# A change to a kernel

A Trainium2 kernel in raw Bass. Each change is traced through the code before it is run; then its result is given, and at the end why.

## The inputs

From the reference program:

~~~python
kernel_name = 'mk_prb_d4_jaxref_r8_0833a0'
~~~

The reference program's inputs, by name, type and shape:

~~~text
L0_attn_X: float32 [8, 256, 256]
L0_attn_Wq: float32 [256, 256]
L0_attn_bq: float32 [256]
L0_attn_Wk: float32 [256, 256]
L0_attn_bk: float32 [256]
L0_attn_Wv: float32 [256, 256]
L0_attn_bv: float32 [256]
L0_attn_Wo: float32 [256, 256]
L0_attn_bo: float32 [256]
L0_ffn_Wg: float32 [16, 256]
L0_ffn_W1: float32 [16, 176, 256]
L0_ffn_W3: float32 [16, 176, 256]
L0_ffn_W2: float32 [16, 256, 176]
L0_ffn_Ws1: float32 [352, 256]
L0_ffn_Ws3: float32 [352, 256]
L0_ffn_Ws2: float32 [256, 352]
L1_attn_Wq: float32 [256, 2048]
L1_attn_Wk: float32 [256, 512]
L1_attn_Wv: float32 [256, 512]
L1_attn_Wo: float32 [2048, 256]
L1_ffn_w_gate_up: float32 [2048, 256]
L1_ffn_w_down: float32 [256, 1024]
L2_attn_Wq: float32 [256, 256]
L2_attn_Wk: float32 [256, 256]
L2_attn_Wv: float32 [256, 256]
L2_attn_Wo: float32 [256, 256]
L2_attn_norm_w: float32 [256]
L2_ffn_norm_w: float32 [256]
L2_ffn_gate_w: float32 [32, 256]
L2_ffn_w13: float32 [32, 256, 256]
L2_ffn_w2: float32 [32, 128, 256]
L2_ffn_shared_gate_w: float32 [256, 128]
L2_ffn_shared_up_w: float32 [256, 128]
L2_ffn_shared_down_w: float32 [128, 256]
L3_attn_Wq: float32 [256, 256]
L3_attn_bq: float32 [256]
L3_attn_Wk: float32 [256, 256]
L3_attn_bk: float32 [256]
L3_attn_Wv: float32 [256, 256]
L3_attn_bv: float32 [256]
L3_attn_Wo: float32 [256, 256]
L3_attn_bo: float32 [256]
L3_ffn_router_w: float32 [64, 256]
L3_ffn_router_bias: float32 [64]
L3_ffn_gate_w: float32 [64, 64, 256]
L3_ffn_up_w: float32 [64, 64, 256]
L3_ffn_down_w: float32 [64, 256, 64]
L3_ffn_sh_gate_w: float32 [2, 256, 256]
L3_ffn_sh_up_w: float32 [2, 256, 256]
L3_ffn_sh_down_w: float32 [2, 256, 256]
~~~

## The kernel

This version passes the check below. Parts that the changes do not touch are left out, as marked.

~~~python
from contextlib import ExitStack
import numpy as np
import concourse.bass as bass
from concourse import mybir
STAGES = "0a,0f,1a,1f,2a,2f,3a,3f".split(",")
ALU = mybir.AluOpType
ACT = mybir.ActivationFunctionType
F32 = mybir.dt.float32
BF16 = mybir.dt.bfloat16
F32R = mybir.dt.float32r
I32 = mybir.dt.int32
AX_X = mybir.AxisListType.X
P = 128
D = 256
KD = D // P
SEQ = 256
NB = 8
TOK = NB * SEQ
NT = TOK // P
QT = SEQ // P
# ... lines 21 to 23 left out
SMALL = ("wq", "wk", "wv", "wo", "bq", "bk", "bv", "bo")
CONSTS = ("ident", "cmask", "cmask01", "before", "ones")
class Chain:
    def __init__(self, eng, sem, base=0):
        self.eng, self.sem, self.base, self.count = eng, sem, base, 0
# ... lines 29 to 32 left out
class Space:
    def __init__(self, nc, ctx, name):
        self.nc, self.ctx, self.name = nc, ctx, name
        self.sems = []
        ctx.callback(self.close)
    def sb(self, name, shape, dtype=F32):
        return self.ctx.enter_context(self.nc.sbuf_tensor(f"{self.name}_{name}", shape, dtype))
    def ps(self, name, shape, dtype=F32):
        return self.ctx.enter_context(self.nc.psum_tensor(f"{self.name}_{name}", shape, dtype))
    def sem(self, name):
        self.sems.append(self.nc.alloc_semaphore(name=f"{self.name}_{name}"))
        return self.sems[-1]
    def close(self):
# ... lines 46 to 63 stand in the diff
def store_all(nc, sp, out, const):
# ... lines 65 to 67 left out
        def _(sync):
            sync.dma_start(out.rearrange("b (s p) d -> p (b s) d", p=P), const["x"][:, :, :]).then_inc(stored, 16)
            sync.wait_ge(stored, 16)
def normalize(nc, name, src, const, xn, xT, eps, rms, w_dram=None, add_src=False):
    with ExitStack() as ctx:
        sp = Space(nc, ctx, name)
# ... lines 74 to 91 left out
        with nc.Block() as block:
            if w_dram is not None:
                @block.sync
                def _(sync):
                    sync.dma_start(wcol[:, :], w_dram).then_inc(w_in, 16)
# ... lines 97 to 126 left out
            def _(pe):
                for t in range(NT):
                    pe.wait_ge(xn_ready, t + 1)
                    if t >= 2:
                        pe.wait_ge(copied, t - 1)
                    for k in range(KD):
                        last = nc.tensor.transpose(pT[t % 2][:, k, :], xn[:, t, k * P:(k + 1) * P], ident[:, :])
                    last.then_inc(turned, 1)
            @block.scalar
            def _(act):
# ... lines 137 to 141 left out
                for t in range(NT):
# ... lines 143 to 146 left out
                    else:
                        for k in range(KD):
                            last = nc.scalar.activation(xT[:, k, t * P:(t + 1) * P], pT[t % 2][:, k, :],
                                                        ACT.Copy, scale=wcol[:, k:k + 1])
# ... lines 151 to 165 stand in the diff
        sp = Space(nc, ctx, name)
# ... lines 167 to 197 left out
        shifted = sp.sem("shifted")
# ... lines 199 to 205 stand in the diff
            gsel = sp.sb("gsel", [P, NT, GR])
            geq = sp.sb("geq", [P, NT, GR])
        if blocks:
# ... lines 209 to 211 left out
        with nc.Block() as block:
            @block.sync
            def _(sync):
                sync.dma_start(w[:, :, :], w_dram).then_inc(w_in, 16)
                sync.dma_start(order[:, :], const["order_dram"][:, 0:E]).then_inc(w_in, 16)
                sync.dma_start(count_up[:, :], const["count_up_dram"]).then_inc(w_in, 16)
# ... lines 218 to 228 stand in the diff
                for t in range(NT):
                    for k in range(KD):
                        last = nc.tensor.matmul(plog[t // per][:, t % per, :], xT[:, k, t * P:(t + 1) * P], w[:, k, :],
                                                start=(k == 0), stop=(k == KD - 1))
                last.then_inc(logits, 1)
                pe.wait_ge(chosen, 1)
                for i in range(banks):
                    nc.tensor.matmul(prank[i][:, :, :], const["before"][:, :], sel[:, i * per:(i + 1) * per, :],
                                     start=True, stop=True)
                    last = nc.tensor.matmul(ptot[i][:, :, :], const["ones"][:, :], sel[:, i * per:(i + 1) * per, :],
                                            start=True, stop=True)
                last.then_inc(ranked, 1)
            @block.scalar
            def _(act):
                act.wait_ge(shifted, 1)
                nc.scalar.activation(ex[:, :, :], ex[:, :, :], ACT.Exp).then_inc(exped, 1)
            @block.vector
            def _(dve):
# ... lines 247 to 315 left out
                ch.link(nc.vector.scalar_tensor_tensor(out=pos[:, :, :],
                                                       in0=begins_at.unsqueeze(1).broadcast_to([P, NT, E]), scalar=unit,
                                                       in1=pos[:, :, :], op0=ALU.mult, op1=ALU.add))
                for j in range(K):
# ... lines 320 to 326 stand in the diff
                                                           in1=where[:, :, :], op0=ALU.mult, op1=ALU.add))
                ch.link(nc.vector.tensor_copy(slot[:, :, :], where[:, :, :]))
# ... lines 329 to 341 left out
                if blocks:
                    table, n = blocks
# ... lines 344 to 346 left out
                    ch.link(nc.vector.tensor_reduce(owner[:, :], passed[:, :, :], AX_X, ALU.add))
# ... lines 348 to 354 stand in the diff
    N = len(work)
    routed = [n for n, b in enumerate(work) if b[0] == "routed"]
# ... lines 357 to 363 stand in the diff
        xgT = [sp.sb(f"xgT{i}", [P, KD, P]) for i in range(2)]
        gate = [sp.sb(f"gate{i}", [P, I]) for i in range(2)]
# ... lines 366 to 368 left out
        yg = [sp.sb(f"yg{i}", [P, D]) for i in range(GR)]
        wcol = sp.sb("wcol", [P, KD])
        pX = [sp.ps(f"pX{i}", [P, KD, P]) for i in range(2)]
        pG = [sp.ps(f"pG{i}", [P, 512]) for i in range(2)]
# ... lines 373 to 379 stand in the diff
        xT_ready = sp.sem("xT_ready")
# ... lines 381 to 388 left out
        combined = sp.sem("combined")
        ident = const["ident"]
        def after(eng, sem, value):
            if value > 0:
                eng.wait_ge(sem, value)
        with nc.Block() as block:
            @block.sync
# ... lines 396 to 401 stand in the diff
                            sync.wait_ge(x_turned, routed[r - XR] + 1)
                        b = work[routed[r]][1]
                        sync.dma_start(xs[r % XR][:, :], xg[b * P:(b + 1) * P, :]).then_inc(x_in[r % XR], 16)
                    if r >= 6:
                        q = r - 6
# ... lines 407 to 415 stand in the diff
                    nc.gpsimd.indirect_dma_start(out=yg[i % GR][:, :], out_offset=None, in_=y[0:len(routed) * P, :],
                                                 in_offset=bass.IndirectOffsetOnAxis(ap=slot[:, t, j:j + 1], axis=0)
                                                 ).then_inc(g_in[i % GR], 16)
            @block.tensor
            def _(pe):
# ... lines 421 to 429 left out
                def turn_x(n):
                    after(pe, xT_ready, n - 1)
                    if work[n][0] == "routed":
                        r = turn[n]
                        pe.wait_ge(x_in[r % XR], 16 * (r // XR + 1))
                        rows = xs[r % XR][:, :]
                    else:
                        rows = xn[:, work[n][1], :]
# ... lines 438 to 507 left out
            def _(dve):
# ... lines 509 to 514 left out
                def add_shared(n):
# ... lines 516 to 519 left out
                    nc.vector.tensor_tensor(const["x"][:, t, :], const["x"][:, t, :], pY[n % 2][:, :],
                                            ALU.add).then_inc(shared_read, 1)
# ... lines 522 to 537 left out
                for i, (t, j) in enumerate(gathers):
                    dve.wait_ge(g_in[i % GR], 16 * (i // GR + 1))
                    after(dve, combined, i - 3)
                    nc.vector.scalar_tensor_tensor(out=const["x"][:, t, :], in0=yg[i % GR][:, :],
                                                   scalar=wt[:, t, j:j + 1], in1=const["x"][:, t, :],
# ... lines 543 to 549 stand in the diff
    NX = extra[0].shape[2] if extra else 0
    G = 3 if extra else 2
    TH = HALF // P
    with ExitStack() as ctx:
        sp = Space(nc, ctx, name)
# ... lines 555 to 579 left out
        zeroed = sp.sem("zeroed")
# ... lines 581 to 587 left out
        fex_done = sp.sem("fex_done")
# ... lines 589 to 594 stand in the diff
            at = [(half * HALF + g * GRP, GRP) for g in range(2)]
            return at + ([(TOK, NX)] if extra else [])
        x_pieces = [(xT, 0, GRP), (xT, GRP, GRP)] + ([(extra[0], TOK, NX)] if extra else []) + \
            [(xT, HALF, GRP), (xT, HALF + GRP, GRP)]
        def pieces(eng, body):
            whole = n_pieces // 2 - (0 if odd else 1)
            with eng.Fori(0, whole) as i:
                body(2 * i, 0, i, True)
                body(2 * i + 1, 1, i, True)
            if odd:
                body(n_pieces - 1, 0, n_pieces // 2, False)
            else:
                body(n_pieces - 2, 0, whole, True)
                body(n_pieces - 1, 1, whole, False)
        with nc.Block() as block:
            @block.sync
            def _(sync):
# ... lines 612 to 614 left out
                for half in range(2):
                    done = half * n_pieces
                    for buf in range(2):
# ... lines 618 to 626 stand in the diff
                                sync.wait_ge(w_used, 2 * i + (done + buf - 1))
                                load(2 * i + buf, buf)
                    if odd:
                        sync.wait_ge(w_used, done + n_pieces - 2)
                        load(n_pieces - 1, 0)
            @block.tensor
            def _(pe):
                def piece(half, p, buf, turn):
# ... lines 635 to 680 left out
                for half in range(2):
                    pe.wait_ge(added, half * (TH // 2))
# ... lines 683 to 694 left out
                    if extra:
                        pe.wait_ge(w_used, (half + 1) * n_pieces)
# ... lines 697 to 699 left out
                        for t in range(TH):
                            at = half * HALF + t * P
                            nc.tensor.matmul(pout[t // 2][:, t % 2, :], extra[1][:, at:at + P], fex[0:NX, :],
                                             start=False, stop=False, skip_group_check=True)
                    for i in range(TH // 2):
# ... lines 705 to 714 stand in the diff
                    def piece(half, p, buf, turn):
                        pool.wait_ge(w_in[buf], turn * 16 + 16 * (half * per_buf[buf] + 1))
                        pool.wait_ge(c_done, p * G + G * (half * n_pieces + 1 + (half and buf == 0 and odd)))
                        nc.gpsimd.tensor_tensor(spread[buf][0:R, :], w[buf][0:R, KD * 2 * P + D:KD * 2 * P + D + P],
                                                const["ones"][0:R, :], ALU.mult).then_inc(spread_ready, 1)
                    for half in range(2):
                        with pool.Fori(0, n_pieces // 2) as i:
                            for buf in range(2):
                                piece(half, 2 * i + buf, buf, i)
                        if odd:
                            piece(half, n_pieces - 1, 0, n_pieces // 2)
            @block.scalar
            def _(act):
# ... lines 728 to 730 left out
                act.sem_inc(silu_done, 1)
                for xs, at, width in x_pieces:
                    src = xs[:, :, at:at + width] if xs is xT else xs[:, :, :]
                    nc.scalar.activation(xh[:, :, at:at + width], src, ACT.Copy).then_inc(xh_ready, 1)
                for half in range(2):
# ... lines 736 to 743 left out
                    if half:
                        act.wait_ge(w_used, n_pieces)
# ... lines 746 to 751 left out
            def _(dve):
# ... lines 753 to 756 left out
                nc.vector.memset(zero[:, :], 0.0).then_inc(zeroed, 1)
                dve.sem_inc(prod_done, 1)
                if cT is not None:
                    dve.sem_inc(hid_done, 1)
                for i, (xs, at, width) in enumerate(x_pieces):
                    dve.wait_ge(xh_ready, i + 1)
# ... lines 763 to 773 stand in the diff
                            to = prod if cT is not None else hid[g]
                            last = nc.vector.tensor_tensor(to[:, 0:width], gate[g % 2][:, 0:width], pu[:, 0:width],
                                                           ALU.mult)
                            last.then_inc(prod_done, 1)
                            if cT is not None:
                                dve.wait_ge(prod_done, m + 2)
                                dve.wait_ge(c_done, m + (2 * G + 1))
                                nc.vector.tensor_tensor(hid[g][:, 0:width], prod[:, 0:width], pc[:, 0:width],
                                                        ALU.mult).then_inc(hid_done, 1)
# ... lines 783 to 804 stand in the diff
        pair = sp.sb("pair", [P, S2])
        xs = [sp.sb(f"xs{i}", [P, D]) for i in range(XR)]
        xgT = [sp.sb(f"xgT{i}", [P, KD, P]) for i in range(2)]
        gate = [sp.sb(f"gate{i}", [P, 2, S2]) for i in range(2)]
# ... lines 809 to 815 stand in the diff
        py = [sp.ps(f"py{i}", [P, 512]) for i in range(2)]
# ... lines 817 to 824 stand in the diff
        g_done = sp.sem("g_done")
        u_done = sp.sem("u_done")
        masked = sp.sem("masked")
        hid_ready = sp.sem("hid_ready")
# ... lines 829 to 835 stand in the diff
                eng.wait_ge(sem, value)
        def cols(buf):
            return buf[:, 0:2 * S2].rearrange("p (j s) -> p j s", j=2)
        with nc.Block() as block:
            @block.sync
            def _(sync):
                sync.dma_start(pair[:, :], a["slot_pair"]).then_inc(pair_in, 16)
                for q in range(SCH + 4):
                    if q < SCH:
# ... lines 845 to 865 stand in the diff
                    after(pe, xT_ready, q - 1)
                    pe.wait_ge(x_in[q % XR], 16 * (q // XR + 1))
# ... lines 868 to 870 left out
                def hidden(q):
                    pe.wait_ge(xT_ready, q + 1)
                    pe.wait_ge(w_in[q % NW], 32 * (q // NW + 1))
# ... lines 874 to 897 left out
            def _(act):
# ... lines 899 to 906 left out
                def copy_y(q):
                    act.wait_ge(y_done, q + 1)
                    after(act, y_out[q % YR], 16 * (q // YR))
                    nc.scalar.activation(ys[q % YR][:, :], py[q % 2][:, 0:D], ACT.Copy).then_inc(y_read, 1)
# ... lines 911 to 918 left out
            def _(dve):
                for i in range(2):
                    nc.vector.memset(hid[i][:, :], 0.0).then_inc(zeroed, 1)
                dve.wait_ge(zeroed, 2)
                dve.wait_ge(pair_in, 16)
                for q in range(SCH):
# ... lines 925 to 930 left out
                    dve.wait_ge(u_done, q + 1)
# ... lines 932 to 943 stand in the diff
SC = P + SEQ
AHEAD = 4
# ... lines 946 to 952 stand in the diff
        bq = sp.sb("bq", [P, KD])
# ... lines 954 to 956 left out
        heads = sp.sb("heads", [P, HC])
        bkh = sp.sb("bkh", [P, HS])
        xb = sp.sb("xb", [P, KD, SEQ])
# ... lines 960 to 974 left out
        xb_ready = sp.sem("xb_ready")
# ... lines 976 to 995 left out
        added = sp.sem("added")
        ident, ones, cmask = const["ident"], const["ones"], const["cmask"]
        spans = ((0, P), (P, SC))
        def batches(eng, run):
            with eng.Fori(0, NB - 1) as b:
                run(b, True)
            run(NB - 1, False)
        with nc.Block() as block:
            @block.sync
            def _(sync):
                for n in ("wq", "wk", "wv", "wo"):
# ... lines 1007 to 1019 stand in the diff
                    pool.wait_ge(inv_ready, b * HS + (h + 1))
                    for t, (lo, hi) in enumerate(spans):
                        rows = s[:, h % SLOTS, lo:hi]
                        last = nc.gpsimd.tensor_tensor(rows, rows, rinv[:, h, t:t + 1].broadcast_to([P, hi - lo]),
                                                       ALU.mult)
                    last.then_inc(scaled, 1)
# ... lines 1026 to 1039 stand in the diff
                    pe.wait_ge(xb_ready, b + 1)
                    for n, bank, done in (("wk", 1, k_done), ("wq", 0, q_done)):
                        for c in range(KD):
                            to = ring[bank + c] if n == "wk" else ring[bank]
                            at = 0 if n == "wk" else c * SEQ
# ... lines 1045 to 1055 left out
                def scores(b, h):
                    if h >= 4:
                        pe.wait_ge(s_read, b * HS + (h - 3))
# ... lines 1059 to 1132 left out
                def run(b, more):
                    for h in range(AHEAD):
                        exps(b, h)
                    for h in range(HS):
                        if h % 2 == 0:
                            act.wait_ge(turned, b * HS + (h + 1 + SLOTS))
                            nc.scalar.activation(pT[0][:, :], ppT[0][:, 0:SC], ACT.Copy).then_inc(even_copied, 1)
                        if h + AHEAD < HS:
                            exps(b, h + AHEAD)
                    if more:
                        load_qk(b + 1)
# ... lines 1144 to 1148 left out
            def _(dve):
# ... lines 1150 to 1172 left out
                def run(b, more):
# ... lines 1174 to 1190 left out
                    nc.vector.tensor_tensor(const["x"][:, bass.ds(2 * b, QT), :], const["x"][:, bass.ds(2 * b, QT), :],
                                            pend[:, :].rearrange("p (t d) -> p t d", t=QT), ALU.add).then_inc(added, 1)
                dve.sem_inc(odd_copied, 1)
                dve.sem_inc(o_ready, 1)
                dve.sem_inc(added, 1)
                dve.sem_inc(turned, SLOTS)
# ... lines 1197 to 1207 left out
                    inverse(0, h)
# ... lines 1209 to 1215 stand in the diff
        cm = sp.sb("cm", [P, SC])
        xb = sp.sb("xb", [P, KD, SEQ])
# ... lines 1218 to 1235 left out
        xb_ready = sp.sem("xb_ready")
# ... lines 1237 to 1251 left out
        with nc.Block() as block:
            @block.sync
            def _(sync):
# ... lines 1255 to 1268 stand in the diff
                    pe.wait_ge(xb_ready, b + 1)
# ... lines 1270 to 1283 left out
                            last = nc.tensor.matmul(pv[:, t, :], xb[:, c, t * P:(t + 1) * P], wts["wv"][:, c, :],
                                                    start=(c == 0), stop=(c == KD - 1))
# ... lines 1286 to 1372 left out
        sp = Space(nc, ctx, name)
# ... lines 1374 to 1377 left out
        added = sp.sem("added")
        with nc.Block() as block:
            @block.sync
            def _(sync):
                sync.dma_start(w[:, :, :], w_dram).then_inc(w_in, 16)
            @block.tensor
            def _(pe):
                pe.wait_ge(w_in, 16)
                for i in range(NT // 2):
                    if i >= 4:
                        pe.wait_ge(added, i - 3)
                    for t in (2 * i, 2 * i + 1):
                        for k in range(KD):
                            last = nc.tensor.matmul(po[i % 4][:, t % 2, :], xT[:, k, t * P:(t + 1) * P], w[:, k, :],
                                                    start=(k == 0), stop=(k == KD - 1))
                    last.then_inc(done, 1)
            @block.vector
            def _(dve):
                for i in range(NT // 2):
                    dve.wait_ge(done, i + 1)
                    nc.vector.tensor_tensor(const["x"][:, 2 * i:2 * i + 2, :], const["x"][:, 2 * i:2 * i + 2, :],
                                            po[i % 4][:, :, :], ALU.add).then_inc(added, 1)
HQ = 16
HKV = 4
GQ = HQ // HKV
HB = GQ + 1
EH = 128
NBLK = 2 * HB * QT
NTT = NBLK // 4
def attention_mixed(nc, name, const, xT, w):
    scale = float(EH) ** -0.5
    with ExitStack() as ctx:
        sp = Space(nc, ctx, name)
        wq = sp.sb("wq", [P, KD, HKV, GQ * EH])
        wk = sp.sb("wk", [P, KD, HKV * EH])
        wv = sp.sb("wv", [P, KD, HKV * EH])
# ... lines 1414 to 1417 left out
        xb = sp.sb("xb", [P, KD, SEQ])
# ... lines 1419 to 1449 left out
        xb_ready = sp.sem("xb_ready")
# ... lines 1451 to 1483 left out
        added = sp.sem("added")
# ... lines 1485 to 1497 left out
        with nc.Block() as block:
            @block.sync
            def _(sync):
                sync.dma_start(wk[:, :, :], w["wk"]).then_inc(w_in, 16)
                sync.dma_start(wv[:, :, :], w["wv"]).then_inc(w_in, 16)
                sync.dma_start(wq[:, :, :, :], w["wq"]).then_inc(w_in, 16)
                for to, n in ((cos, "cos"), (sin, "sin"), (decay, "decay"), (wo, "wo")):
                    sync.dma_start(to[:, :, :], w[n]).then_inc(w_in, 16)
# ... lines 1506 to 1527 left out
                def run(i, b, gr, nxt):
                    if nxt:
                        if gr == HKV - 1:
                            pool.wait_ge(v_done, i + 1)
                            load(nxt[1])
                        rotate(nxt[0])
# ... lines 1534 to 1730 left out
            def _(dve):
# ... lines 1732 to 1790 left out
                def run(i, b, gr, nxt):
# ... lines 1792 to 1811 left out
                    nc.vector.tensor_tensor(const["x"][:, bass.ds(2 * b, QT), :], const["x"][:, bass.ds(2 * b, QT), :],
                                            pout[:, :, :], ALU.add).then_inc(added, 1)
# ... lines 1814 to 1818 left out
def program(nc, a, out):
    with ExitStack() as ctx:
        sp = Space(nc, ctx, "all")
        const = {"x": sp.sb("x", [P, NT, D])}
# ... lines 1823 to 1829 left out
        xn = sp.sb("xn", [P, NT, D])
# ... lines 1831 to 1863 stand in the diff
            attention_mixed(nc, "a1", const, xT, {k: a["L1_" + k] for k in ("wq", "wk", "wv", "wo", "cos", "sin", "decay")})
        if "1f" in STAGES:
            gated_ffn(nc, "f1", const, xT, a["L1_bank"], 8)
        if "2a" in STAGES or "2f" in STAGES:
            normalize(nc, "n2", const["x"], const, xn, xT, 1e-5, False)
# ... lines 1869 to 1909 stand in the diff
    a = {"X": f["L0_attn_X"]}
    def bank(w1, w3, w2, expert_of):
        rows = w1.shape[0]
        n = -(-rows // P)
        E = int(expert_of.max()) + 1
# ... lines 1915 to 1941 left out
    E, I = f["L0_ffn_W1"].shape[:2]
# ... lines 1943 to 1955 left out
    E, I = f["L2_ffn_w2"].shape[:2]
    w13 = f["L2_ffn_w13"].transpose(0, 2, 1)
    def resident(w1, w3, w2):
        n, I = w1.shape[:2]
# ... lines 1960 to 1972 left out
    E, I = f["L3_ffn_gate_w"].shape[:2]
    S, SF = f["L3_ffn_sh_gate_w"].shape[:2]
# ... lines 1975 to 2009 left out
~~~

## The check

Each version is built for the chip and then run in the instruction-level simulator with its race detector on. The run must end, and the outputs must be finite and agree with the reference within bounds. A version can fail by a data race, a semaphore race, a deadlock, NaN or inf, wrong values, a read of memory that it has not written, or a refusal by the build. The simulator fills memory that was never written with NaN and refuses most reads of bytes that still belong to an earlier tile.

## Change 1, to the kernel above

~~~diff
--- before.py
+++ after.py
@@ -46,18 +46,27 @@
         if self.sems:
             self.nc.clear_and_free_semaphores(self.sems)
             self.nc.all_engine_barrier()
-def setup(nc, x_dram, const):
+def setup(nc, x_dram, const, blank):
     with ExitStack() as ctx:
-        load_all(nc, Space(nc, ctx, "setup"), x_dram, const)
-def load_all(nc, sp, x_dram, const):
+        load_all(nc, Space(nc, ctx, "setup"), x_dram, const, blank)
+def load_all(nc, sp, x_dram, const, blank):
     loaded = sp.sem("loaded")
+    zeroed = sp.sem("zeroed")
+    rows, zeros, cleared = blank
     with nc.Block() as block:
+        @block.gpsimd
+        def _(pool):
+            nc.gpsimd.memset(zeros[:, :], 0.0).then_inc(zeroed, 1)
         @block.sync
         def _(sync):
             sync.dma_start(const["x"][:, :, :], x_dram.rearrange("b (s p) d -> p (b s) d", p=P)).then_inc(loaded, 16)
             for name in CONSTS:
                 sync.dma_start(const[name][:, :], const[name + "_dram"]).then_inc(loaded, 16)
             sync.wait_ge(loaded, 16 * (1 + len(CONSTS)))
+            sync.wait_ge(zeroed, 1)
+            step = zeros.shape[1]
+            for at in range(0, rows.shape[1], step):
+                sync.dma_start(rows[:, at:at + step], zeros[:, :]).then_inc(cleared, 16)
 def store(nc, out, const):
     with ExitStack() as ctx:
         store_all(nc, Space(nc, ctx, "store"), out, const)
@@ -151,15 +160,12 @@
                         last.then_inc(copied, 1)
 OOB = 65536.0
 THR = 16
-def dispatch_rows(nc, pool, xn, xg, n_rows, slot_d, K, dispatched):
-    for t in range(NT):
-        for j in range(K):
-            nc.gpsimd.indirect_dma_start(out=xg[:, :], out_offset=bass.IndirectOffsetOnAxis(ap=slot_d[:, t, j:j + 1], axis=0),
-                                         in_=xn[:, t, :], in_offset=None, bounds_check=n_rows - 1,
-                                         oob_is_err=False).then_inc(dispatched, 16)
-    pool.wait_ge(dispatched, 16 * NT * K)
-def route_slots(nc, name, const, xT, w_dram, E, K, slot_d, slot, wt, send=None, groups=None, bias_dram=None,
-                renorm=True, cap=None, fixed=None, blocks=None):
+def dispatch_row(nc, xn, xg, n_rows, slot_d, t, j, dispatched):
+    nc.gpsimd.indirect_dma_start(out=xg[:, :], out_offset=bass.IndirectOffsetOnAxis(ap=slot_d[:, t, j:j + 1], axis=0),
+                                 in_=xn[:, t, :], in_offset=None, bounds_check=n_rows - 1,
+                                 oob_is_err=False).then_inc(dispatched, 16)
+def route_slots(nc, name, const, xT, w_dram, E, K, slot_d, slot, wt, groups=None, bias_dram=None,
+                renorm=True, cap=None, fixed=None, blocks=None, cleared=None):
     per = min(NT, 512 // E)
     banks = NT // per
     with ExitStack() as ctx:
@@ -199,7 +205,6 @@
         exped = sp.sem("exped")
         chosen = sp.sem("chosen")
         ranked = sp.sem("ranked")
-        placed = sp.sem("placed")
         if groups:
             GR, GK = groups
             gs = sp.sb("gs", [P, NT, GR])
@@ -218,11 +223,8 @@
                 sync.dma_start(blocks_of[:, :], const["blocks_of_dram"]).then_inc(w_in, 16)
                 if bias_dram is not None:
                     sync.dma_start(bias[:, :], bias_dram[0, :].partition_broadcast(P)).then_inc(w_in, 16)
-            @block.gpsimd
-            def _(pool):
-                pool.wait_ge(placed, 1)
-                if send:
-                    send(pool)
+                if cleared:
+                    sync.wait_ge(*cleared)
             @block.tensor
             def _(pe):
                 pe.wait_ge(w_in, 16 * n_in)
@@ -320,7 +322,6 @@
                     ch.link(nc.vector.tensor_tensor(eq[:, :, :], hot[j][:, :, :], pos[:, :, :], ALU.mult))
                     ch.link(nc.vector.tensor_reduce(where[:, :, j], eq[:, :, :], AX_X, ALU.add))
                 ch.link(nc.vector.tensor_copy(slot_d[:, :, :], where[:, :, :]))
-                dve.sem_inc(placed, 1)
                 if cap:
                     ch.link(nc.vector.tensor_scalar(past[:, :, :], where[:, :, :], OOB, None, ALU.is_ge))
                     ch.link(nc.vector.scalar_tensor_tensor(out=where[:, :, :], in0=past[:, :, :], scalar=-OOB,
@@ -348,7 +349,8 @@
                     ch.link(nc.vector.tensor_scalar(table[:, :], owner[:, :], float(E - 1), None, ALU.min))
 def combine_order(K):
     return [(t, j) for t0 in range(0, NT, 4) for j in range(K) for t in range(t0, t0 + 4)]
-def block_experts(nc, name, const, xn, wres, w_loaded, I, table, work, xg, y, slot, wt, K, wcol_dram=None):
+def block_experts(nc, name, const, xn, wres, w_loaded, I, table, work, xg, y, slot, wt, K, wcol_dram=None,
+                  y_out=None, rows_in=None):
     XR, YR, GR = 4, 4, 8
     parts = [(0, P)] if I == P else [(0, P), (P, I)]
     W2 = 2 * KD * I
@@ -357,7 +359,7 @@
     shared = [n for n, b in enumerate(work) if b[0] == "shared"]
     NR = len(routed)
     turn = {n: r for r, n in enumerate(routed)} | {n: r for r, n in enumerate(shared)}
-    gathers = combine_order(K)
+    gathers = [] if y_out else combine_order(K)
     with ExitStack() as ctx:
         sp = Space(nc, ctx, name)
         xs = [sp.sb(f"xs{i}", [P, D]) for i in range(XR)]
@@ -373,7 +375,7 @@
         pH = [sp.ps(f"pH{i}", [P, 2, P]) for i in range(2)]
         pY = [sp.ps(f"pY{i}", [P, D]) for i in range(2)]
         x_in = [sp.sem(f"x_in{i}") for i in range(XR)]
-        y_out = [sp.sem(f"y_out{i}") for i in range(YR)]
+        y_out = y_out or [sp.sem(f"y_out{i}") for i in range(YR)]
         g_in = [sp.sem(f"g_in{i}") for i in range(GR)]
         wcol_in = sp.sem("wcol_in")
         x_turned = sp.sem("x_turned")
@@ -396,6 +398,7 @@
             def _(sync):
                 if wcol_dram is not None:
                     sync.dma_start(wcol[:, :], wcol_dram).then_inc(wcol_in, 16)
+                sync.wait_ge(*rows_in)
                 for r in range(NR + 6):
                     if r < NR:
                         if r >= XR:
@@ -407,9 +410,11 @@
                         b = work[routed[q]][1]
                         sync.wait_ge(routed_read, q + 1)
                         sync.dma_start(y[b * P:(b + 1) * P, :], ys[q % YR][:, :]).then_inc(y_out[q % YR], 16)
+                for i in range(YR):
+                    sync.wait_ge(y_out[i], 16 * len(range(i, NR, YR)))
             @block.gpsimd
             def _(pool):
-                for i in range(YR):
+                for i in range(YR if gathers else 0):
                     pool.wait_ge(y_out[i], 16 * len(range(i, NR, YR)))
                 for i, (t, j) in enumerate(gathers):
                     after(pool, combined, i + 1 - GR)
@@ -543,7 +548,7 @@
                                                    op0=ALU.mult, op1=ALU.add).then_inc(combined, 1)
 HALF = TOK // 2
 GRP = 512
-def gated_ffn(nc, name, const, xT, bank, n_pieces, cT=None, extra=None, send=None, resident=None):
+def gated_ffn(nc, name, const, xT, bank, n_pieces, cT=None, extra=None, combine=None):
     R = cT.shape[0] if cT is not None else 0
     WB = bank.shape[2]
     W13 = KD * 2 * P
@@ -589,6 +594,13 @@
         out_done = sp.sem("out_done")
         added = sp.sem("added")
         hidden_ready = hid_done if cT is not None else prod_done
+        if combine:
+            GR = 8
+            y, slot, wt, K, y_ready = combine
+            gathers = combine_order(K)
+            yg = [sp.sb(f"yg{i}", [P, D]) for i in range(GR)]
+            g_in = [sp.sem(f"g_in{i}") for i in range(GR)]
+            combined = sp.sem("combined")
         odd = n_pieces % 2
         per_buf = [(n_pieces + 1) // 2, n_pieces // 2]
         def groups(half):
@@ -618,9 +630,6 @@
                         if half:
                             sync.wait_ge(w_used, done - 1 + buf + (odd if buf == 0 else 0))
                         load(buf, buf)
-                    if half == 0 and resident:
-                        for to, of, loaded in resident:
-                            sync.dma_start(to, of).then_inc(loaded, 16)
                     if n_pieces // 2 > 1:
                         with sync.Fori(1, n_pieces // 2) as i:
                             for buf in range(2):
@@ -705,10 +714,17 @@
                         last = nc.tensor.matmul(pout[i][:, :, :], zero[:, 0:P], zero[:, :], start=False, stop=True,
                                                 skip_group_check=True)
                     last.then_inc(out_done, 1)
-            if send:
+            if combine:
                 @block.gpsimd
                 def _(pool):
-                    send(pool)
+                    for sem, value in y_ready:
+                        pool.wait_ge(sem, value)
+                    for i, (t, j) in enumerate(gathers):
+                        if i >= GR:
+                            pool.wait_ge(combined, i + 1 - GR)
+                        nc.gpsimd.indirect_dma_start(out=yg[i % GR][:, :], out_offset=None, in_=y,
+                                                     in_offset=bass.IndirectOffsetOnAxis(ap=slot[:, t, j:j + 1], axis=0)
+                                                     ).then_inc(g_in[i % GR], 16)
             if cT is not None:
                 @block.gpsimd
                 def _(pool):
@@ -763,11 +779,31 @@
                     src = xs[:, :, at:at + width] if xs is xT else xs[:, :, :]
                     nc.vector.tensor_tensor(xl[:, :, at:at + width], src, xh[:, :, at:at + width],
                                             ALU.subtract).then_inc(xl_ready, 1)
+                taken = 0
+                def add_rows(n):
+                    nonlocal taken
+                    for i in range(taken, n):
+                        t, j = gathers[i]
+                        dve.wait_ge(g_in[i % GR], 16 * (i // GR + 1))
+                        if i >= 4:
+                            dve.wait_ge(combined, i - 3)
+                        nc.vector.scalar_tensor_tensor(out=const["x"][:, t, :], in0=yg[i % GR][:, :],
+                                                       scalar=wt[:, t, j:j + 1], in1=const["x"][:, t, :],
+                                                       op0=ALU.mult, op1=ALU.add).then_inc(combined, 1)
+                    taken = n
+                def loop(body):
+                    if not combine:
+                        pieces(dve, body)
+                        return
+                    for p in range(n_pieces):
+                        body(p, p % 2, p // 2, p + 1 < n_pieces)
                 for half in range(2):
                     def piece(p, buf, turn, more):
                         n = p + half * n_pieces
                         for g, (at, width) in enumerate(groups(half)):
                             m = n * G + g
+                            if combine:
+                                add_rows(len(gathers) * m // (2 * G * n_pieces))
                             dve.wait_ge(silu_done, m + 2)
                             dve.wait_ge(u_done, m + 1)
                             dve.wait_ge(hidden_ready, m + 1)
@@ -783,22 +819,27 @@
                         if more:
                             split_weights(n + 1, 1 - buf)
                     split_weights(half * n_pieces, 0)
-                    pieces(dve, piece)
+                    loop(piece)
                     dve.wait_ge(out_done, half + 1)
+                    if combine:
+                        dve.wait_ge(combined, taken)
                     for i in range(TH // 2):
                         t = half * TH + 2 * i
                         nc.vector.tensor_tensor(const["x"][:, t:t + 2, :], const["x"][:, t:t + 2, :],
                                                 pout[i][:, :, :], ALU.add).then_inc(added, 1)
+                    if combine:
+                        dve.wait_ge(added, (half + 1) * (TH // 2))
+                if combine:
+                    add_rows(len(gathers))
 CAP = 32
 SEX = 64
 SE = P // CAP
 SCH = SEX // SE
 NSLOT = SEX * CAP
-def slot_experts(nc, name, const, a, bank, xg, y, slot, wt, K):
-    NW, XR, YR, GR = 4, 4, 4, 8
+def slot_experts(nc, name, const, a, bank, xg, y, y_out, rows_in):
+    NW, XR, YR = 4, 4, 4
     WB = KD * 2 * P + D
     S2 = 2 * CAP
-    gathers = combine_order(K)
     with ExitStack() as ctx:
         sp = Space(nc, ctx, name)
         w = [[sp.sb(f"w{i}_{j}", [P, WB]) for j in range(2)] for i in range(NW)]
@@ -809,7 +850,6 @@
         prod = [sp.sb(f"prod{i}", [P, 2, S2]) for i in range(2)]
         hid = [sp.sb(f"hid{i}", [P, 3 * P]) for i in range(2)]
         ys = [sp.sb(f"ys{i}", [P, D]) for i in range(YR)]
-        yg = [sp.sb(f"yg{i}", [P, D]) for i in range(GR)]
         pX = [sp.ps(f"pX{i}", [P, KD, P]) for i in range(2)]
         pg = [sp.ps(f"pg{i}", [P, 512]) for i in range(2)]
         pu = [sp.ps(f"pu{i}", [P, 512]) for i in range(2)]
@@ -817,8 +857,6 @@
         pair_in = sp.sem("pair_in")
         w_in = [sp.sem(f"w_in{i}") for i in range(NW)]
         x_in = [sp.sem(f"x_in{i}") for i in range(XR)]
-        y_out = [sp.sem(f"y_out{i}") for i in range(YR)]
-        g_in = [sp.sem(f"g_in{i}") for i in range(GR)]
         x_turned = sp.sem("x_turned")
         xT_ready = sp.sem("xT_ready")
         zeroed = sp.sem("zeroed")
@@ -829,7 +867,6 @@
         silu_ready = sp.sem("silu_ready")
         y_done = sp.sem("y_done")
         y_read = sp.sem("y_read")
-        combined = sp.sem("combined")
         ident = const["ident"]
         def after(eng, sem, value):
             if value > 0:
@@ -845,21 +882,16 @@
                         after(sync, y_done, q + 1 - NW)
                         for j in range(2):
                             sync.dma_start(w[q % NW][j][:, :], bank[2 * q + j, :, 0:WB]).then_inc(w_in[q % NW], 16)
+                        if q == 0:
+                            sync.wait_ge(*rows_in)
                         after(sync, x_turned, q + 1 - XR)
                         sync.dma_start(xs[q % XR][:, :], xg[q * P:(q + 1) * P, :]).then_inc(x_in[q % XR], 16)
                     if q >= 4:
                         r = q - 4
                         sync.wait_ge(y_read, r + 1)
                         sync.dma_start(y[r * P:(r + 1) * P, :], ys[r % YR][:, :]).then_inc(y_out[r % YR], 16)
-            @block.gpsimd
-            def _(pool):
                 for i in range(YR):
-                    pool.wait_ge(y_out[i], 16 * (SCH // YR))
-                for i, (t, j) in enumerate(gathers):
-                    after(pool, combined, i + 1 - GR)
-                    nc.gpsimd.indirect_dma_start(out=yg[i % GR][:, :], out_offset=None, in_=y[0:NSLOT, :],
-                                                 in_offset=bass.IndirectOffsetOnAxis(ap=slot[:, t, j:j + 1], axis=0)
-                                                 ).then_inc(g_in[i % GR], 16)
+                    sync.wait_ge(y_out[i], 16 * (SCH // YR))
             @block.tensor
             def _(pe):
                 def turn_x(q):
@@ -932,12 +964,6 @@
                     after(dve, y_done, q - 1)
                     nc.vector.tensor_tensor(hid[q % 2][:, :].rearrange("p (j c) -> p j c", j=2)[:, :, 0:S2],
                                             prod[q % 2][:, :, :], cols(pu[q % 2]), ALU.mult).then_inc(hid_ready, 1)
-                for i, (t, j) in enumerate(gathers):
-                    dve.wait_ge(g_in[i % GR], 16 * (i // GR + 1))
-                    after(dve, combined, i - 3)
-                    nc.vector.scalar_tensor_tensor(out=const["x"][:, t, :], in0=yg[i % GR][:, :],
-                                                   scalar=wt[:, t, j:j + 1], in1=const["x"][:, t, :],
-                                                   op0=ALU.mult, op1=ALU.add).then_inc(combined, 1)
 HS = 16
 DH = D // HS
 HC = P // DH
@@ -946,7 +972,7 @@
 SUMS_AHEAD = 3
 SLOTS = 2 * AHEAD
 VS = P + DH
-def attention_small(nc, name, const, xT, w, scale, blank=None):
+def attention_small(nc, name, const, xT, w, scale, send, resident=()):
     with ExitStack() as ctx:
         sp = Space(nc, ctx, name)
         wts = {n: sp.sb(n, [P, KD, D]) for n in ("wq", "wk", "wv", "wo")}
@@ -1007,13 +1033,8 @@
                     sync.dma_start(wts[n][:, :, :], w[n]).then_inc(w_in, 16)
                 for to, n in ((bq, "bq"), (bk, "bk"), (bv, "bv"), (bo, "bo"), (heads, "heads")):
                     sync.dma_start(to[:, :], w[n]).then_inc(w_in, 16)
-                if blank:
-                    rows, zeros, zeroed, cleared = blank
-                    sync.wait_ge(zeroed, 1)
-                    step = zeros.shape[1]
-                    for at in range(0, rows.shape[1], step):
-                        sync.dma_start(rows[:, at:at + step], zeros[:, :]).then_inc(cleared, 16)
-                    sync.wait_ge(cleared, 16 * (rows.shape[1] // step))
+                for to, of, loaded in resident:
+                    sync.dma_start(to, of).then_inc(loaded, 16)
             @block.gpsimd
             def _(pool):
                 def scale_rows(b, h):
@@ -1026,14 +1047,15 @@
                 def run(b, more):
                     for h in range(HS):
                         scale_rows(b, h)
+                        if h % 2:
+                            send(b * (HS // 2) + h // 2)
                         if more and h == HC:
                             pool.wait_ge(v_done, b + 1)
                             nc.gpsimd.tensor_copy(xb[:, :, :], xT[:, :, bass.ds(b * SEQ + SEQ, SEQ)]
                                                   ).then_inc(xb_ready, 1)
                 nc.gpsimd.tensor_copy(xb[:, :, :], xT[:, :, 0:SEQ]).then_inc(xb_ready, 1)
-                if blank:
-                    nc.gpsimd.memset(blank[1][:, :], 0.0).then_inc(blank[2], 1)
-                batches(pool, run)
+                for b in range(NB):
+                    run(b, b + 1 < NB)
             @block.tensor
             def _(pe):
                 def project(b):
@@ -1209,7 +1231,7 @@
                 batches(dve, run)
 HL = 2
 EL = D // HL
-def linear_attention(nc, name, const, xT, w, o, resident=None):
+def linear_attention(nc, name, const, xT, w, o, resident, send):
     with ExitStack() as ctx:
         sp = Space(nc, ctx, name)
         wts = {n: sp.sb(n, [P, KD, D]) for n in ("wq", "wk", "wv")}
@@ -1255,14 +1277,15 @@
                 for n in ("wq", "wk", "wv"):
                     sync.dma_start(wts[n][:, :, :], w[n]).then_inc(w_in, 16)
                 sync.dma_start(cm[:, :], const["cmask01T_dram"]).then_inc(w_in, 16)
-                if resident:
-                    for to, of, loaded in resident:
-                        sync.dma_start(to, of).then_inc(loaded, 16)
+                for to, of, loaded in resident:
+                    sync.dma_start(to, of).then_inc(loaded, 16)
             @block.gpsimd
             def _(pool):
-                with pool.Fori(0, NB) as b:
+                for b in range(NB):
                     pool.wait_ge(v_done, b + 1)
-                    nc.gpsimd.tensor_copy(xb[:, :, :], xT[:, :, bass.ds(b * SEQ, SEQ)]).then_inc(xb_ready, 1)
+                    nc.gpsimd.tensor_copy(xb[:, :, :], xT[:, :, b * SEQ:(b + 1) * SEQ]).then_inc(xb_ready, 1)
+                    for i in range(8 * b, 8 * b + 8):
+                        send(i)
             @block.tensor
             def _(pe):
                 def project_batch(b, first=False):
@@ -1831,33 +1854,37 @@
         xT = sp.sb("xT", [P, KD, TOK])
         xg = nc.dram_tensor("xg", (96 * P, D), F32, kind="Internal").ap()
         y = nc.dram_tensor("y", (96 * P, D), F32, kind="Internal").ap()
-        setup(nc, a["X"], const)
-        if "0a" in STAGES or "0f" in STAGES:
-            normalize(nc, "n0", const["x"], const, xn, xT, 1e-5, False)
-        if "0a" in STAGES:
+        def slots(kept):
+            return (kept.sb("slot_d", [P, NT, 4], I32), kept.sb("slot", [P, NT, 4], I32), kept.sb("wt", [P, NT, 4]),
+                    kept.sem("dispatched"), [kept.sem(f"y_out{i}") for i in range(4)])
+        def sender(n_rows, slot_d, dispatched):
+            return lambda i: dispatch_row(nc, xn, xg, n_rows, slot_d, i // 4, i % 4, dispatched)
+        ALL_SENT = 16 * NT * 4
+        with ExitStack() as layer:
+            E, I, NBLK = 16, 176, 80
+            kept = Space(nc, layer, "l0")
+            slot_d, slot, wt, dispatched, y_out = slots(kept)
+            table = kept.sb("table", [1, NBLK], I32)
+            w_loaded = kept.sem("w_loaded")
             with ExitStack() as first:
                 sp0 = Space(nc, first, "blank")
                 zeros = sp0.sb("zeros", [P, 6144])
-                blank = (xg.rearrange("(p r) d -> p (r d)", p=P), zeros, sp0.sem("zeroed"), sp0.sem("cleared"))
+                cleared = sp0.sem("cleared")
+                rows = xg.rearrange("(p r) d -> p (r d)", p=P)
+                setup(nc, a["X"], const, (rows, zeros, cleared))
+                normalize(nc, "n0", const["x"], const, xn, xT, 1e-5, False)
+                route_slots(nc, "r0", const, xT, a["L0_Wg"], E, 4, slot_d, slot, wt, groups=(4, 2), renorm=False,
+                            blocks=(table, NBLK), cleared=(cleared, 16 * (rows.shape[1] // zeros.shape[1])))
+            with ExitStack() as experts:
+                wres = Space(nc, experts, "l0e").sb("wres", [P, E, 2 * KD * I + 2 * D])
+                resident = [(wres[:, e:e + 4, :], a["L0_resident"][:, e:e + 4, :], w_loaded) for e in range(0, E, 4)]
                 attention_small(nc, "a0", const, xT, {**{k: a["L0_" + k] for k in SMALL}, "heads": a["heads"]}, 0.25,
-                                blank)
-        with ExitStack() as layer:
-            E, I, NBLK = 16, 176, 80
-            kept = Space(nc, layer, "l0")
-            wres = kept.sb("wres", [P, E, 2 * KD * I + 2 * D])
-            table = kept.sb("table", [1, NBLK], I32)
-            slot_d = kept.sb("slot_d", [P, NT, 4], I32)
-            slot = kept.sb("slot", [P, NT, 4], I32)
-            wt = kept.sb("wt", [P, NT, 4])
-            w_loaded = kept.sem("w_loaded")
-            dispatched = kept.sem("dispatched")
-            route_slots(nc, "r0", const, xT, a["L0_Wg"], E, 4, slot_d, slot, wt, groups=(4, 2), renorm=False,
-                        blocks=(table, NBLK))
-            resident = [(wres[:, e:e + 4, :], a["L0_resident"][:, e:e + 4, :], w_loaded) for e in range(0, E, 4)]
-            gated_ffn(nc, "f0", const, xT, a["L0_shared"], 3, resident=resident,
-                      send=lambda pool: dispatch_rows(nc, pool, xn, xg, NBLK * P, slot_d, 4, dispatched))
-            work = [("routed", b) for b in range(NBLK)]
-            block_experts(nc, "e0", const, xn, wres, [(w_loaded, 16 * len(resident))], I, table, work, xg, y, slot, wt, 4)
+                                sender(NBLK * P, slot_d, dispatched), resident)
+                work = [("routed", b) for b in range(NBLK)]
+                block_experts(nc, "e0", const, xn, wres, [(w_loaded, 16 * len(resident))], I, table, work, xg, y, slot,
+                              wt, 4, y_out=y_out, rows_in=(dispatched, ALL_SENT))
+            gated_ffn(nc, "f0", const, xT, a["L0_shared"], 3,
+                      combine=(y[0:NBLK * P, :], slot, wt, 4, [(sem, 16 * NBLK // 4) for sem in y_out]))
         if "1a" in STAGES or "1f" in STAGES:
             normalize(nc, "n1", const["x"], const, xn, xT, 1e-5, False)
         if "1a" in STAGES:
@@ -1869,41 +1896,36 @@
         with ExitStack() as layer:
             E, NBLK = 32, 96
             kept = Space(nc, layer, "l2")
+            table = kept.sb("table", [1, NBLK], I32)
+            slot_d, slot, wt, dispatched, y_out = slots(kept)
+            w_loaded = kept.sem("w_loaded")
+            o = kept.sb("o", [P, NT, D])
+            fT = o[:, :, :].rearrange("p t d -> p (t d)").rearrange("p (k c) -> p k c", k=KD)
+            normalize(nc, "n2f", xn, const, xn, fT, 1e-6, True, a["L2_ffn_norm"], add_src=True)
+            route_slots(nc, "r2", const, fT, a["L2_gate"], E, 4, slot_d, slot, wt, cap=2 * TOK * 4 // E,
+                        blocks=(table, NBLK))
             wres = kept.sb("wres", [P, E + 1, 6 * P])
-            table = kept.sb("table", [1, NBLK], I32)
-            slot_d = kept.sb("slot_d", [P, NT, 4], I32)
-            slot = kept.sb("slot", [P, NT, 4], I32)
-            wt = kept.sb("wt", [P, NT, 4])
-            w_loaded = kept.sem("w_loaded")
-            dispatched = kept.sem("dispatched")
             resident = [(wres[:, e:e + 11, :], a["L2_resident"][:, e:e + 11, :], w_loaded) for e in range(0, E + 1, 11)]
-            with nc.sbuf_tensor("o2", [P, NT, D], F32) as o:
-                linear_attention(nc, "a2", const, xT, {k: a["L2_" + k] for k in ("wq", "wk", "wv")}, o, resident)
-                normalize(nc, "n2o", o, const, o, xT, 1e-6, True, a["L2_attn_norm"])
+            linear_attention(nc, "a2", const, xT, {k: a["L2_" + k] for k in ("wq", "wk", "wv")}, o, resident,
+                             sender(NBLK * P, slot_d, dispatched))
+            normalize(nc, "n2o", o, const, o, xT, 1e-6, True, a["L2_attn_norm"])
             project(nc, "p2", const, xT, a["L2_wo"])
-            normalize(nc, "n2f", xn, const, xn, xT, 1e-6, True, a["L2_ffn_norm"], add_src=True)
-            route_slots(nc, "r2", const, xT, a["L2_gate"], E, 4, slot_d, slot, wt,
-                        send=lambda pool: dispatch_rows(nc, pool, xn, xg, NBLK * P, slot_d, 4, dispatched),
-                        cap=2 * TOK * 4 // E, blocks=(table, NBLK))
             work = [("shared", t, E) for t in range(NT // 2)] + [("routed", b) for b in range(NBLK)] + \
                 [("shared", t, E) for t in range(NT // 2, NT)]
             block_experts(nc, "e2", const, xn, wres, [(w_loaded, 16 * len(resident))], P, table, work, xg, y, slot, wt, 4,
-                          a["L2_ffn_norm"])
+                          a["L2_ffn_norm"], rows_in=(dispatched, ALL_SENT))
         if "3a" in STAGES or "3f" in STAGES:
             normalize(nc, "n3", const["x"], const, xn, xT, 1e-5, False)
-        if "3a" in STAGES:
-            attention_small(nc, "a3", const, xT, {**{k: a["L3_" + k] for k in SMALL}, "heads": a["heads"]}, 0.25)
         with ExitStack() as layer:
             kept = Space(nc, layer, "l3")
-            slot_d = kept.sb("slot_d", [P, NT, 4], I32)
-            slot = kept.sb("slot", [P, NT, 4], I32)
-            wt = kept.sb("wt", [P, NT, 4])
-            dispatched = kept.sem("dispatched")
+            slot_d, slot, wt, dispatched, y_out = slots(kept)
             route_slots(nc, "r3", const, xT, a["L3_router"], SEX, 4, slot_d, slot, wt, bias_dram=a["L3_router_bias"],
                         cap=CAP, fixed=CAP)
+            attention_small(nc, "a3", const, xT, {**{k: a["L3_" + k] for k in SMALL}, "heads": a["heads"]}, 0.25,
+                            sender(NSLOT, slot_d, dispatched))
+            slot_experts(nc, "s3", const, a, a["L3_bank"], xg, y, y_out, rows_in=(dispatched, ALL_SENT))
             gated_ffn(nc, "f3", const, xT, a["L3_shared"], 4,
-                      send=lambda pool: dispatch_rows(nc, pool, xn, xg, NSLOT, slot_d, 4, dispatched))
-            slot_experts(nc, "s3", const, a, a["L3_bank"], xg, y, slot, wt, 4)
+                      combine=(y[0:NSLOT, :], slot, wt, 4, [(sem, 16 * SCH // 4) for sem in y_out]))
         store(nc, out, const)
 def host_layout(inp):
     f = {k: np.asarray(v) for k, v in inp.items()}
~~~

### Trace

1. The diff, in order.
 - `setup`/`load_all`: a Pool memset of `zeros`, then zeroing DMAs into `xg`, counted on `cleared`.
 - `dispatch_rows` becomes `dispatch_row(t, j)`.
 - `route_slots` loses `placed` and `send`, and gains a sync wait on `cleared`.
 - `block_experts` gains `y_out` and `rows_in`; `gathers` is empty when `y_out` is given; sync ends by waiting `y_out`.
 - `gated_ffn` loses `resident` and `send`, and gains `combine` (`yg`, `g_in`, `combined`), with a DVE loop unrolled.
 - `slot_experts` loses its gathers and combine.
 - `attention_small` and `linear_attention` unroll their Pool loops, call `send(i)` and load `resident`.
 - `program` reorders routing, attention, experts and FFN; `o` now serves as `fT`.

2. Zeroing. `rows` is [128, 96*256 = 24576] and the step is 6144, so there are 4 DMAs and a total of 64. The wait is `16 * (24576 // 6144)` = 64, which matches. Could `zeros` be read before its memset? `sync.wait_ge(zeroed, 1)` precedes the four DMAs. Could `zeros` or the semaphore go away early? Both belong to `first`, which closes after `route_slots`, whose sync stream waits for all 64. `setup` clears only `loaded` and `zeroed`, both already waited for. Closed.

3. The removed `placed`. `slot_d` is now read by sends in a later Block rather than in the routing Block. DVE writes it with `tensor_copy(slot_d...)`, followed by further `ch.link` instructions, and the routing Block ends before attention opens. In the cap branch only `past` and `where` are written afterwards. Closed by the Block boundary, on which `slot` and `wt` rest as well.

4. Send counts. In attention, `if h % 2: send(b * (HS // 2) + h // 2)` gives b=0: 0..7, b=3: 24..31, b=7: 56..63. In linear attention, `range(8*b, 8*b+8)` also gives 0..63. With t=i//4 and j=i%4 every pair of 16 by 4 is sent once. The total is 64*16 = 1024 = `ALL_SENT`. An intermediate count could mislead, since the Trainium skill says only a full count proves that all DMAs on a shared semaphore landed; sync waits for the full 1024 before any `xg` read. Closed.

5. Lifetime of `xn` and `xg`. Does anything write `xn` during the sends? In layers 0 and 3 attention takes `xT`. In layer 2 `n2f` rewrites `xn` before the sends, and `n2o` works on `o`. The next write of `xn` is a later `normalize`, after an experts Block whose sync waited for `dispatched`. Writes to `xg` in layer 0 follow the wait on `cleared`; in layers 2 and 3 they follow earlier experts Blocks whose loads were consumed. Closed.

6. Layer 2 reorder. Originally `n2f` overwrote `xT` after attention; now it must leave `xT` for attention. It writes `fT`, a view of `o` as [P, 2, 2048]: 16*256 = 4096 = 2*2048 elements. `route_slots` reads `fT`, then `linear_attention` writes `o` in a later Block. The source is `xn`, from `n2`, unaffected by attention. What `add_src` does is in left-out lines; the printed source is `xn`, and an addition into x commutes with the attention output. Nothing printed makes it depend on the post-attention x.

7. Pool unrolling. `run(b, b + 1 < NB)` keeps `more` true for b=0..6 and false for 7, as in `batches`. Waits such as `b * HS + (h + 1)` are absolute values: 1 at the start, 128 at the end. The sends wait for nothing, so Pool cannot stall on another engine through them. In linear attention the first wait is still `v_done` 1. The operands are SBUF and DRAM, legal for Pool. Closed.

8. Weights. `resident` increments `w_loaded` by 16 for each of 4 parts (layer 0) and of 3 (layer 2); the experts wait for `16 * len(resident)`. In layer 0 `wres` may reuse the bytes of `zeros`; their readers were waited for through `cleared`. Closed.

9. `y_out`. Layer 0: 80 blocks over 4 semaphores give 20 each, 320 = 16*80//4. Layer 3: 16 chunks give 4 each, 64 = 16*16//4. The semaphores sit in `kept`, so no clear happens before `gated_ffn` waits for them. In layer 2 `y_out` is None, so local semaphores and 64 gathers remain. Closed.

10. `gated_ffn` combine. Layer 0 has n_pieces=3 and G=2, so m is 0..11 and `64*m // 12` gives 0, 5, 10, ... 26 at m=5, 58 at m=11, then 64. Layer 3 has 4 pieces and m up to 15, giving 60, then 64. `loop` passes (p, p%2, p//2, p+1<n), the same tuples as `pieces`. A deadlock question: DVE waits for `g_in`; Pool waits for `y_ready`, already met, and for `combined` i-7. Gather 8 needs combine 0, which of the gathers needs gather 0 only. No cycle.

11. Same-tile DVE accumulation. `combine_order` repeats a t after 4 entries; entry i waits `combined` i-3, so entry 4 waits 1, which is entry 0. At the half boundary `wait_ge(combined, taken)` (26 in layer 0) precedes the `pout` adds, and `added` 4 then 8 precedes further `add_rows`. Entry 26 touches t in 4..7, which the first half's adds wrote; the `added` wait closes it. A `yg` slot is refilled only after `combined` i-7. Closed.

12. Signatures. `attention_small`, `linear_attention`, `slot_experts` and `block_experts` are called with matching arguments; `GR` and `gathers` have no printed remaining use in `slot_experts`.

13. Space. In layer 0 attention now holds `wres`, 16*1216*4 = 77,824 bytes, instead of 24,576 of `zeros`; the attention total cannot be formed from printed lines. In layer 2 `o` (16 KiB) now lives through the experts: x, xn, xT and o take 64 KiB and `wres` 99 KiB, so 163 KiB, plus about 25 KiB of printed and similar expert buffers and a few KiB of constants, below the roughly 208 KiB usable.

14. Weighing. No ordering, count or liveness fault follows from the printed lines. The riskiest new access is the DVE's mixed adds into `const["x"]`, closed by the paired `combined` and `added` waits. The remaining doubt is SBUF space in layer 0 attention. The forecast is a pass.

Verdict before the run: it passes the check (chance of passing: 79 in 100).

### Result

The version passed the check. It also gave the right result on a Trainium2 chip.

## Why change 1 passed

A near version failed with a data race:

~~~text
RaceCondition: Single-core race (core 0)
WRITE(f3_xh) without proper synchronization with prior op READ(s3_ys0) that updates l3_y_out0 to 64, but this WRITE only waited on l3_y_out0 >= 48 since its last clear or decrement (380 increments before that are not counted). The prior op is SDMA packets on HWDGE queue of SP (qSPDynamicHW) engines 0,1,2,3,4,5,6,7,8,9,10,11,12,13,14,15 (#498 on engine 0).
[cut]
~~~

From that version to this one:

~~~diff
--- before.py
+++ after.py
@@ -411,4 +411,6 @@
                         sync.wait_ge(routed_read, q + 1)
                         sync.dma_start(y[b * P:(b + 1) * P, :], ys[q % YR][:, :]).then_inc(y_out[q % YR], 16)
+                for i in range(YR):
+                    sync.wait_ge(y_out[i], 16 * len(range(i, NR, YR)))
             @block.gpsimd
             def _(pool):
@@ -889,4 +891,6 @@
                         sync.wait_ge(y_read, r + 1)
                         sync.dma_start(y[r * P:(r + 1) * P, :], ys[r % YR][:, :]).then_inc(y_out[r % YR], 16)
+                for i in range(YR):
+                    sync.wait_ge(y_out[i], 16 * (SCH // YR))
             @block.tensor
             def _(pe):
~~~

The easiest place to break is the hand-over of `ys` when `slot_experts` ends. The change removes the Pool block that held `pool.wait_ge(y_out[i], 16 * (SCH // YR))`, and moves that wait to the Pool of the next Block as `y_ready`. There it orders only Pool, while ScalarE writes `xh` with `nc.scalar.activation(xh[:, :, at:at + width], src, ACT.Copy)`, and `f3_xh` takes over bytes of the freed `s3_ys0`.

The near version lacks the closing waits, and the message names this pair. SCH is 16, so `ys0` is stored at r = 0, 4, 8, 12, and the last store brings `l3_y_out0` to 64. The 48 in the message equals the wait in `copy_y` at q = 12, `16 * (q // YR)`, which covers only the first three stores.

The passing version ends sync with `sync.wait_ge(y_out[i], 16 * (SCH // YR))` = 64, inside the experts Block, before the space is released. `block_experts` gets the same close, 16 * 20 = 320 in layer 0, where its Pool wait is skipped because `gathers` is empty. The printed message names only f3, and the two waits were not tried apart.

The rule is the message's: a compute engine's write must be ordered behind the completion of the earlier DMA read of those bytes, here by a wait for its full count. The Trainium skill's DMA page agrees that only the full count shows completion.

The trace in hindsight. The forecast was right. Step 9 came nearest: it counted 320 and 64 correctly, but asked only about semaphore clearing and the gathers, not about the freed `ys` bytes that the closing waits protect. The real risk was therefore closed only in part. Step 3 is false in one detail: before the change only layer 2 sent its rows in the routing Block, while layers 0 and 3 already sent theirs in the Block of `gated_ffn`; its conclusion about the Block boundary stands. Step 6 rested on left-out `add_src` lines, and step 13 on an SBUF total it could not form for layer 0 and an estimated expert buffer size for layer 2; the pass settles that the build finds room and that layer 2's reordering agrees with the reference. Step 14 ranked the adds into `const["x"]` as riskiest; the near version's run points to the stores out of `ys` instead.

To carry over. When a change moves the wait for a store's completion into the next Block, check that the Block which frees the store's source buffer still waits for the full count before another engine can reuse the bytes.
